# A change to a kernel

A Trainium2 kernel in raw Bass. Each change is traced through the code before it is run; then its result is given, and at the end why.

## The inputs

From the reference program:

~~~python
kernel_name = 'mk_dlrm_tower_d1_rec_r8_92f896'
~~~

The reference program's inputs, by name, type and shape:

~~~text
dense_ctx: float32 [512, 16]
ids: int32 [512, 39]
tbl_0: float32 [125000, 16]
tbl_1: float32 [1000, 16]
tbl_2: float32 [1000, 16]
tbl_3: float32 [125000, 16]
tbl_4: float32 [125000, 16]
tbl_5: float32 [1000, 16]
tbl_6: float32 [1250, 16]
tbl_7: float32 [125000, 16]
tbl_8: float32 [12500, 16]
tbl_9: float32 [125000, 16]
tbl_10: float32 [125000, 16]
tbl_11: float32 [125000, 16]
tbl_12: float32 [125000, 16]
tbl_13: float32 [1000, 16]
tbl_14: float32 [125000, 16]
tbl_15: float32 [1250, 16]
tbl_16: float32 [1250, 16]
tbl_17: float32 [1250, 16]
tbl_18: float32 [1000, 16]
tbl_19: float32 [125000, 16]
tbl_20: float32 [12500, 16]
tbl_21: float32 [1250, 16]
tbl_22: float32 [1250, 16]
tbl_23: float32 [125000, 16]
tbl_24: float32 [12500, 16]
tbl_25: float32 [12500, 16]
tbl_26: float32 [1250, 16]
tbl_27: float32 [1250, 16]
tbl_28: float32 [1250, 16]
tbl_29: float32 [12500, 16]
tbl_30: float32 [1250, 16]
tbl_31: float32 [1000, 16]
tbl_32: float32 [1000, 16]
tbl_33: float32 [1250, 16]
tbl_34: float32 [125000, 16]
tbl_35: float32 [125000, 16]
tbl_36: float32 [1000, 16]
tbl_37: float32 [12500, 16]
tbl_38: float32 [1250, 16]
W_top1: float32 [272, 512]
b_top1: float32 [512]
W_top2: float32 [512, 256]
b_top2: float32 [256]
W_top3: float32 [256, 1]
L0_rec_W1: float32 [128, 39, 39]
L0_rec_b1: float32 [128]
L0_rec_W2: float32 [128, 128, 39]
L0_rec_b2: float32 [128]
~~~

## The kernel

This version passes the check below.

~~~python
from contextlib import ExitStack
import concourse.bass as bass
from concourse import mybir
F32 = mybir.dt.float32
F32R = mybir.dt.float32r
I32 = mybir.dt.int32
ALU = mybir.AluOpType
ACT = mybir.ActivationFunctionType
AX = mybir.AxisListType
P = 128
M = 39
D = 16
S = 128
STACK = 3
ROWS = STACK * M
SHIFTS = (M + 1) // 2
PAIR_TILES = -(-SHIFTS // STACK)
WINDOW = M + STACK * PAIR_TILES - 1
LAST_ROWS = (SHIFTS - STACK * (PAIR_TILES - 1)) * M
CD = 4
CW = CD * P
FIELDS_IN_BANK = 4
BANKS = -(-M // FIELDS_IN_BANK)
SHORT = BANKS * FIELDS_IN_BANK - M
SLOTS = CD * BANKS
OWNER = "VSSVSSVSVS"
RING = {"V": 2, "S": 4}
V_BANKS, S_BANKS = OWNER.count("V"), OWNER.count("S")
TILE_ACCS = V_BANKS * FIELDS_IN_BANK - SHORT
ACCS = CD * TILE_ACCS
SUMS = 2 + FIELDS_IN_BANK + FIELDS_IN_BANK
POOL_SUMS = 2
LAST_BANK = POOL_SUMS + FIELDS_IN_BANK
PRODUCT_AT = [4 * t + 2 for t in range(PAIR_TILES)]
PAIR_AT = [4 * t + 6 for t in range(PAIR_TILES)]
SCALARS_AT = 1
X1_COPY_AT = 33
X1_SPLIT_AT = 36
TURN_AT = 18
TURN_COPY_AT = 21
FOLD_AT = 6
def fields_of(slot):
    width = FIELDS_IN_BANK - SHORT if slot == 0 else FIELDS_IN_BANK
    first = FIELDS_IN_BANK * slot - (SHORT if slot > 0 else 0)
    return first, width
def nth(slot):
    k, own = divmod(slot, BANKS)
    return k * OWNER.count(OWNER[own]) + OWNER[:own].count(OWNER[own])
def accs_before(slot):
    k, own = divmod(slot, V_BANKS)
    return k * TILE_ACCS + own * FIELDS_IN_BANK - (SHORT if own else 0)
def after(engine, semaphore, value):
    if isinstance(value, int) and value <= 0:
        return
    engine.wait_ge(semaphore, value)
def build(nc, ids, tables, ctx_t, w1_a, w1_b, b1, w2_t, b2, ident,
          w_top1, b_top1, w_top2, b_top2, w_top3, x0_rows, out):
    B = ids.shape[0]
    TILES = B // P
    CHUNKS_IN_TILE = D // CD
    CHUNKS = TILES * CHUNKS_IN_TILE
    PAIRS = CHUNKS // 2
    N1, N2 = w_top1.shape[1], w_top2.shape[1]
    T1, T2 = N1 // P, N2 // P
    CTX = ctx_t.shape[0]
    with ExitStack() as ctx:
        def sb(name, shape, dt=F32):
            return ctx.enter_context(nc.sbuf_tensor(name, shape, dt))
        def psum(name, shape, dt=F32):
            return ctx.enter_context(nc.psum_tensor(name, shape, dt))
        def sem(name):
            return ctx.enter_context(nc.semaphore(name))
        idx_all = sb("idx_all", [P, TILES, M], I32)
        ident_f = sb("ident_f", [P, P])
        w1_sym = sb("w1_sym", [ROWS, PAIR_TILES, S])
        w1_other = sb("w1_other", [ROWS, PAIR_TILES, S])
        w2_f = sb("w2_f", [S, M * S])
        w2_hi = sb("w2_hi", [S, M * S], F32R)
        w2_lo = sb("w2_lo", [S, M * S], F32R)
        b1_col = sb("b1_col", [S, 1])
        b2_rows = sb("b2_rows", [P, S])
        wt1 = sb("wt1", [P, 2, N1])
        wt1_ctx = sb("wt1_ctx", [CTX, N1])
        wt2 = sb("wt2", [P, T1, N2])
        wt3 = sb("wt3", [P, T2])
        bt1 = sb("bt1", [P, T1])
        bt2 = sb("bt2", [P, T2])
        ctx_sb = sb("ctx_sb", [CTX, B])
        gathered = sb("gathered", [P, M, TILES * D])
        staged = [sb(f"staged{i}", [P, CD, M]) for i in range(2)]
        x0_chunk = [sb(f"x0_chunk{i}", [P, CD, M]) for i in range(2)]
        x0_t = [sb(f"x0_t{i}", [2 * M, CW // 2]) for i in range(2)]
        plain = [sb(f"plain{i}", [ROWS, CW]) for i in range(2)]
        rotated = [sb(f"rotated{i}", [ROWS, PAIR_TILES, CW]) for i in range(2)]
        x1 = sb("x1", [S, CW])
        x1_hi = [sb(f"x1_hi{i}", [S, CW], F32R) for i in range(2)]
        x1_lo = [sb(f"x1_lo{i}", [S, CW], F32R) for i in range(2)]
        prods = [sb(f"prods{i}", [P, S_BANKS - 1, FIELDS_IN_BANK * S]) for i in range(2)]
        pool_sum = sb("pool_sum", [P, 3, FIELDS_IN_BANK * S])
        sums = [sb(f"sums{i}", [P, SUMS, S]) for i in range(2)]
        x2 = sb("x2", [P, 2, S])
        p1_chunk = sb("p1_chunk", [S, CHUNKS * P])
        p2_chunk = sb("p2_chunk", [P, CHUNKS * S])
        p1_t = sb("p1_t", [S, B])
        p2 = sb("p2", [P, TILES, S])
        p2_t = sb("p2_t", [S, B])
        h1 = w2_f[:, 0:T1 * B].rearrange("p (t b) -> p t b", t=T1)
        h2 = w2_f[:, T1 * B:(T1 + T2) * B].rearrange("p (t b) -> p t b", t=T2)
        y_row = sb("y_row", [1, B])
        y_bank = {o: [psum(f"y_bank_{o}{i}", [P, FIELDS_IN_BANK * S]) for i in range(RING[o])] for o in "VS"}
        turn_bank = psum("turn_bank", [P, CW])
        x1_bank = psum("x1_bank", [P, CW])
        h1_bank = [turn_bank, x1_bank, *y_bank["V"]]
        p2_bank, *h2_bank, row_bank = y_bank["S"]
        ids_in = sem("ids_in")
        w1_in = sem("w1_in")
        ident_in = sem("ident_in")
        w2_in = sem("w2_in")
        b2_in = sem("b2_in")
        top_in = sem("top_in")
        rows_in = [sem(f"rows_in{i}") for i in range(TILES)]
        out_sent = sem("out_sent")
        w1_zeroed = sem("w1_zeroed")
        w1_done = sem("w1_done")
        w2_hi_done = sem("w2_hi_done")
        w2_lo_done = sem("w2_lo_done")
        x0_staged = sem("x0_staged")
        x0_done = sem("x0_done")
        turned = sem("turned")
        turn_copied = sem("turn_copied")
        x0_sent = sem("x0_sent")
        first_in = [sem(f"first_in{t}") for t in range(PAIR_TILES + 1)]
        rotated_in = [sem(f"rotated_in{i}") for i in range(2)]
        product_done = sem("product_done")
        pairs_done = sem("pairs_done")
        x1_done = sem("x1_done")
        x1_used = sem("x1_used")
        y_full = {o: sem(f"y_full_{o}") for o in "VS"}
        acc_done = sem("acc_done")
        prods_done = sem("prods_done")
        pool_step = sem("pool_step")
        fold_step = sem("fold_step")
        p1_done = sem("p1_done")
        p2_done = sem("p2_done")
        p2_turned = sem("p2_turned")
        p2_t_done = sem("p2_t_done")
        h1_full = sem("h1_full")
        h1_done = sem("h1_done")
        h2_full = sem("h2_full")
        h2_done = sem("h2_done")
        row_full = sem("row_full")
        y_done = sem("y_done")
        POOL_STEPS = 4
        SENT = 4 * 16
        LAST_POOL = POOL_STEPS
        def chunk_pairs(engine, chunk):
            for half in range(2):
                chunk(half, half)
            with engine.Fori(1, PAIRS - 1) as pair:
                for half in range(2):
                    chunk(pair * 2 + half, half)
            for half in range(2):
                chunk(CHUNKS - 2 + half, half)
        def exists(c):
            return not (isinstance(c, int) and c >= CHUNKS)
        block = ctx.enter_context(nc.Block())
        @block.sync
        def _(sp):
            sp.dma_start(idx_all[:], ids.rearrange("(t p) f -> p t f", p=P)).then_inc(ids_in, 16)
            sp.dma_start(ident_f[:], ident).then_inc(ident_in, 16)
            sp.dma_start(w1_sym[:], w1_a).then_inc(w1_in, 16)
            sp.dma_start(w1_other[:], w1_b).then_inc(w1_in, 16)
            sp.dma_start(b1_col[:], b1.rearrange("(s a) -> s a", a=1)).then_inc(w1_in, 16)
            sp.dma_start(w2_f[:], w2_t).then_inc(w2_in, 16)
            sp.dma_start(b2_rows[:], b2.rearrange("(a s) -> a s", a=1).broadcast_to([P, S])).then_inc(b2_in, 16)
            sp.dma_start(wt1[:], w_top1[0:2 * P, :].rearrange("(t p) n -> p t n", p=P)).then_inc(top_in, 16)
            sp.dma_start(wt1_ctx[:], w_top1[2 * P:2 * P + CTX, :]).then_inc(top_in, 16)
            sp.dma_start(wt2[:], w_top2.rearrange("(t p) n -> p t n", p=P)).then_inc(top_in, 16)
            sp.dma_start(wt3[:], w_top3).then_inc(top_in, 16)
            sp.dma_start(bt1[:], b_top1).then_inc(top_in, 16)
            sp.dma_start(bt2[:], b_top2).then_inc(top_in, 16)
            sp.dma_start(ctx_sb[:], ctx_t).then_inc(top_in, 16)
            def windows(half, first, step, count):
                base = x0_rows[half, first:first + 1, :]
                return bass.AP(tensor=base.tensor, offset=base.offset, ap=[[CW, M], [step * CW, count], [1, CW]])
            def rotate(c, half):
                sp.wait_ge(turn_copied, c + 1)
                for odd in range(2):
                    dims = x0_rows[half].rearrange("f (pair odd b) -> odd f pair b", odd=2, b=P)[odd]
                    own = x0_t[half][odd * M:(odd + 1) * M, :].rearrange("f (pair b) -> f pair b", b=P)
                    sp.dma_start(dims[0:M], own).then_inc(x0_sent, 16)
                    sp.dma_start(dims[M:WINDOW], own[0:WINDOW - M]).then_inc(x0_sent, 16)
                sp.wait_ge(x0_sent, (c + 1) * SENT)
                first = isinstance(c, int) and c == 0
                for shift in range(STACK):
                    rows = slice(shift * M, (shift + 1) * M)
                    sp.dma_start(plain[half][rows, :], x0_rows[half, 0:M, :]
                                 ).then_inc(first_in[PAIR_TILES] if first else rotated_in[half], 16)
                    if not first:
                        sp.dma_start(rotated[half][rows, :, :], windows(half, shift, STACK, PAIR_TILES)
                                     ).then_inc(rotated_in[half], 16)
                if first:
                    for t in range(PAIR_TILES):
                        for shift in range(STACK):
                            rows = slice(shift * M, (shift + 1) * M)
                            at = STACK * t + shift
                            sp.dma_start(rotated[half][rows, t, :], x0_rows[half, at:at + M, :]
                                         ).then_inc(first_in[t], 16)
            for half in range(2):
                rotate(half, half)
            with sp.Fori(1, PAIRS) as pair:
                for half in range(2):
                    rotate(pair * 2 + half, half)
            sp.wait_ge(y_done, 1)
            sp.dma_start(out.rearrange("b a -> a b"), y_row[:]).then_inc(out_sent, 16)
            sp.wait_ge(out_sent, 16)
        TOP_DMAS = 7
        @block.gpsimd
        def _(pool):
            def gather(tile, field):
                nc.gpsimd.indirect_dma_start(
                    out=gathered[:, field, tile * D:(tile + 1) * D], out_offset=None, in_=tables[field],
                    in_offset=bass.IndirectOffsetOnAxis(ap=idx_all[:, tile, field:field + 1], axis=0),
                ).then_inc(rows_in[tile], 16)
            def stage(c):
                pool.wait_ge(rows_in[c // CHUNKS_IN_TILE], 16 * M)
                after(pool, turned, c - 1)
                after(pool, x0_done, c - 1)
                nc.gpsimd.tensor_copy(staged[c % 2][:], gathered[:, :, c * CD:(c + 1) * CD].rearrange("p f d -> p d f")
                                      ).then_inc(x0_staged, 1)
            def sum_products(n, k):
                bank = prods[k % 2]
                total = sums[k % 2][:, POOL_SUMS:LAST_BANK, :].rearrange("p a s -> p (a s)")
                step = n * POOL_STEPS
                pool.wait_ge(prods_done, n * S_BANKS + 2)
                nc.gpsimd.tensor_tensor(pool_sum[:, 0], bank[:, 0], bank[:, 1], ALU.add).then_inc(pool_step, 1)
                pool.wait_ge(prods_done, n * S_BANKS + 4)
                nc.gpsimd.tensor_tensor(pool_sum[:, 1], bank[:, 2], bank[:, 3], ALU.add).then_inc(pool_step, 1)
                pool.wait_ge(pool_step, step + 2)
                nc.gpsimd.tensor_tensor(pool_sum[:, 2], pool_sum[:, 0], pool_sum[:, 1], ALU.add).then_inc(pool_step, 1)
                pool.wait_ge(prods_done, n * S_BANKS + 5)
                pool.wait_ge(pool_step, step + 3)
                after(pool, fold_step, n * 2 - 3)
                nc.gpsimd.tensor_tensor(total, pool_sum[:, 2], bank[:, 4], ALU.add).then_inc(pool_step, 1)
            def issued_by(n):
                if n < 0:
                    return M
                tile, at = divmod(n + D - LEAD, D)
                if tile == 0:
                    return M + EARLY + -(-(M - EARLY) * (at - D + LEAD + 1) // LEAD)
                return min(TILES * M, M * (tile + 1) + -(-M * (at + 1) // D))
            LEAD = 9
            EARLY = 22
            pool.wait_ge(ids_in, 16)
            for field in range(M):
                gather(0, field)
            stage(0)
            stage(1)
            issued = M
            for g in range(issued, issued + EARLY):
                gather(*divmod(g, M))
            issued += EARLY
            for n in range(TILES * D):
                upto = issued_by(n)
                for g in range(issued, upto):
                    gather(*divmod(g, M))
                issued = upto
                sum_products(n, n % CD)
                if n % CD == 0 and n // CD + 2 < CHUNKS:
                    stage(n // CD + 2)
        @block.tensor
        def _(pe):
            def turn(c, half):
                pe.wait_ge(x0_staged, c + 1)
                after(pe, turn_copied, c)
                for k in range(0, CD, 2):
                    last = nc.tensor.transpose(turn_bank[0:2 * M, k // 2 * P:(k // 2 + 1) * P],
                                               staged[half][:, k:k + 2, :].rearrange("p d f -> p (d f)"), ident_f[:])
                last.then_inc(turned, 1)
            def contract_pairs(c, half, t):
                if t == 0:
                    after(pe, x1_done, c * 2)
                pe.wait_ge(product_done, c * PAIR_TILES + (t + 1))
                rows = LAST_ROWS if t == PAIR_TILES - 1 else ROWS
                nc.tensor.matmul(x1_bank[:], w1_sym[0:rows, t, :], rotated[half][0:rows, t, :],
                                 start=(t == 0), stop=(t == PAIR_TILES - 1)).then_inc(pairs_done, 1)
            def chunk(c, half):
                pe.wait_ge(x1_done, c * 2 + 2)
                pe.wait_ge(x1_used, c * 2 + 1)
                for slot in range(SLOTS):
                    if exists(c + 2) and slot == TURN_AT:
                        turn(c + 2, half)
                    if exists(c + 1) and slot in PAIR_AT:
                        contract_pairs(c + 1, 1 - half, PAIR_AT.index(slot))
                    k, own = divmod(slot, BANKS)
                    first, width = fields_of(own)
                    cols = slice(first * S, (first + width) * S)
                    hi = x1_hi[half][:, k * P:(k + 1) * P]
                    lo = x1_lo[half][:, k * P:(k + 1) * P]
                    o = OWNER[own]
                    y = y_bank[o][nth(slot) % RING[o]][:, 0:width * S]
                    if o == "V":
                        after(pe, acc_done, c * ACCS + accs_before(nth(slot) - RING[o] + 1))
                    else:
                        after(pe, prods_done, c * (CD * S_BANKS) + (nth(slot) - RING[o] + 1))
                    nc.tensor.matmul(y, hi, w2_hi[:, cols], start=True, stop=False)
                    nc.tensor.matmul(y, hi, w2_lo[:, cols], start=False, stop=False)
                    nc.tensor.matmul(y, lo, w2_hi[:, cols], start=False, stop=True).then_inc(y_full[o], 1)
            pe.wait_ge(ident_in, 16)
            turn(0, 0)
            turn(1, 1)
            pe.wait_ge(w1_done, 1)
            for t in range(PAIR_TILES):
                contract_pairs(0, 0, t)
            pe.wait_ge(w2_hi_done, 1)
            pe.wait_ge(w2_lo_done, 1)
            chunk_pairs(pe, chunk)
            pe.wait_ge(top_in, 16 * TOP_DMAS)
            pe.wait_ge(p1_done, 1)
            for t in range(T1):
                cols = slice(t * P, (t + 1) * P)
                nc.tensor.matmul(h1_bank[t][:], wt1[:, 0, cols], p1_t[:], start=True, stop=False)
                nc.tensor.matmul(h1_bank[t][:], wt1_ctx[:, cols], ctx_sb[:], start=False, stop=False)
            pe.wait_ge(p2_done, 1)
            for b in range(TILES):
                last = nc.tensor.transpose(p2_bank[:, b * P:(b + 1) * P], p2[:, b, :], ident_f[:])
            last.then_inc(p2_turned, 1)
            pe.wait_ge(p2_t_done, 1)
            for t in range(T1):
                nc.tensor.matmul(h1_bank[t][:], wt1[:, 1, t * P:(t + 1) * P], p2_t[:],
                                 start=False, stop=True).then_inc(h1_full, 1)
            for t in range(T1):
                pe.wait_ge(h1_done, t + 1)
                for u in range(T2):
                    last = nc.tensor.matmul(h2_bank[u][:], wt2[:, t, u * P:(u + 1) * P], h1[:, t, :],
                                            start=(t == 0), stop=(t == T1 - 1))
                    if t == T1 - 1:
                        last.then_inc(h2_full, 1)
            for u in range(T2):
                pe.wait_ge(h2_done, u + 1)
                last = nc.tensor.matmul(row_bank[0:1, :], wt3[:, u:u + 1], h2[:, u, :],
                                        start=(u == 0), stop=(u == T2 - 1))
            last.then_inc(row_full, 1)
        @block.scalar
        def _(act):
            def scalars(c, half):
                act.wait_ge(x0_staged, c + 1)
                after(act, acc_done, (c - 1) * ACCS)
                after(act, prods_done, (c - 1) * (CD * S_BANKS))
                nc.scalar.activation(x0_chunk[half][:], staged[half][:], ACT.Copy).then_inc(x0_done, 1)
            def copy_turned(c, half):
                act.wait_ge(turned, c + 1)
                after(act, x0_sent, (c - 1) * SENT)
                nc.scalar.activation(x0_t[half][:], turn_bank[0:2 * M, 0:CW // 2], ACT.Copy).then_inc(turn_copied, 1)
            def finish_x1(c, half):
                act.wait_ge(pairs_done, (c + 1) * PAIR_TILES)
                after(act, x1_used, c * 2)
                nc.scalar.activation(x1[:], x1_bank[:], ACT.Relu, bias=b1_col[:]).then_inc(x1_done, 1)
                nc.scalar.activation(x1_hi[half][:], x1_bank[:], ACT.Relu, bias=b1_col[:]).then_inc(x1_done, 1)
            def chunk(c, half):
                act.wait_ge(x0_done, c + 1)
                for slot in range(SLOTS):
                    if exists(c + 2) and slot == TURN_COPY_AT:
                        copy_turned(c + 2, half)
                    if exists(c + 1):
                        if slot == SCALARS_AT:
                            scalars(c + 1, 1 - half)
                        if slot == X1_COPY_AT:
                            finish_x1(c + 1, 1 - half)
                    k, own = divmod(slot, BANKS)
                    if OWNER[own] != "S":
                        continue
                    first, width = fields_of(own)
                    bank = OWNER[:own].count("S")
                    act.wait_ge(y_full["S"], c * (CD * S_BANKS) + (nth(slot) + 1))
                    if bank == 0:
                        after(act, pool_step, (c * CD + (k - 1)) * POOL_STEPS)
                    if bank < S_BANKS - 1:
                        to = prods[k % 2][:, bank]
                    else:
                        after(act, fold_step, (c * CD + k) * 2 - 3)
                        to = sums[k % 2][:, LAST_BANK:SUMS, :].rearrange("p a s -> p (a s)")
                    for f in range(width):
                        last = nc.scalar.activation(
                            to[:, f * S:(f + 1) * S], y_bank["S"][nth(slot) % RING["S"]][:, f * S:(f + 1) * S],
                            ACT.Copy, scale=x0_chunk[half][:, k, first + f:first + f + 1])
                    last.then_inc(prods_done, 1)
            act.wait_ge(w2_in, 16)
            nc.scalar.activation(w2_hi[:], w2_f[:], ACT.Copy).then_inc(w2_hi_done, 1)
            act.wait_ge(w1_in, 48)
            copy_turned(0, 0)
            copy_turned(1, 1)
            scalars(0, 0)
            finish_x1(0, 0)
            chunk_pairs(act, chunk)
            act.wait_ge(top_in, 16 * TOP_DMAS)
            for t in range(T1):
                act.wait_ge(h1_full, t + 1)
                nc.scalar.activation(h1[:, t, :], h1_bank[t][:], ACT.Relu, bias=bt1[:, t:t + 1]).then_inc(h1_done, 1)
            for u in range(T2):
                act.wait_ge(h2_full, u + 1)
                nc.scalar.activation(h2[:, u, :], h2_bank[u][:], ACT.Relu, bias=bt2[:, u:u + 1]).then_inc(h2_done, 1)
        @block.vector
        def _(dve):
            def multiply_pairs(c, half, t):
                if isinstance(c, int) and c == 0:
                    dve.wait_ge(first_in[PAIR_TILES], 16 * STACK)
                    dve.wait_ge(first_in[t], 16 * STACK)
                else:
                    dve.wait_ge(rotated_in[half], (c + half) * (16 * STACK))
                pairs = rotated[half][:, t, :]
                nc.vector.tensor_tensor(pairs, pairs, plain[half][:], ALU.mult).then_inc(product_done, 1)
            def split_x1(c, half):
                dve.wait_ge(x1_done, c * 2 + 2)
                nc.vector.tensor_tensor(x1_lo[half][:], x1[:], x1_hi[half][:].bitcast(F32),
                                        ALU.subtract).then_inc(x1_used, 1)
                nc.vector.tensor_reduce(p1_chunk[:, bass.ds(c * P, P)], x1[:].rearrange("h (d b) -> h b d", d=CD),
                                        AX.X, ALU.add).then_inc(x1_used, 1)
            def fold(c, k):
                n = c * CD + k
                here = p2_chunk[:, bass.ds(c * S, S)]
                dve.wait_ge(pool_step, n * POOL_STEPS + LAST_POOL)
                dve.wait_ge(prods_done, n * S_BANKS + S_BANKS)
                dve.wait_ge(acc_done, c * ACCS + (k + 1) * TILE_ACCS)
                nc.vector.tensor_reduce(x2[:, k % 2, :], sums[k % 2][:].rearrange("p a s -> p s a"),
                                        AX.X, ALU.add).then_inc(fold_step, 1)
                dve.wait_ge(fold_step, n * 2 + 1)
                if k == 0:
                    nc.vector.tensor_scalar(here, x2[:, k % 2, :], 0.0, None, ALU.max).then_inc(fold_step, 1)
                else:
                    nc.vector.scalar_tensor_tensor(out=here, in0=x2[:, k % 2, :], scalar=0.0, in1=here,
                                                   op0=ALU.max, op1=ALU.add).then_inc(fold_step, 1)
            def chunk(c, half):
                dve.wait_ge(x0_done, c + 1)
                for slot in range(SLOTS):
                    if exists(c + 1):
                        if slot in PRODUCT_AT:
                            multiply_pairs(c + 1, 1 - half, PRODUCT_AT.index(slot))
                        if slot == X1_SPLIT_AT:
                            split_x1(c + 1, 1 - half)
                    k, own = divmod(slot, BANKS)
                    if own == FOLD_AT:
                        if k > 0:
                            fold(c, k - 1)
                        elif not (isinstance(c, int) and c == 0):
                            fold(c - 1, CD - 1)
                    if OWNER[own] != "V":
                        continue
                    first, width = fields_of(own)
                    dve.wait_ge(y_full["V"], c * (CD * V_BANKS) + (nth(slot) + 1))
                    for f in range(width):
                        step = accs_before(nth(slot)) + f
                        y = y_bank["V"][nth(slot) % RING["V"]][:, f * S:(f + 1) * S]
                        x = x0_chunk[half][:, k, first + f:first + f + 1]
                        acc = sums[k % 2][:, (step - k * TILE_ACCS) % 2, :]
                        after(dve, acc_done, c * ACCS + (step - 1))
                        if own == 0 and f == 0:
                            after(dve, fold_step, (c * CD + k) * 2 - 3)
                        if own == 0 and f == 1:
                            nc.vector.tensor_scalar(acc, y, x, None, ALU.mult).then_inc(acc_done, 1)
                        else:
                            start = own == 0 and f == 0
                            nc.vector.scalar_tensor_tensor(out=acc, in0=y, scalar=x, in1=b2_rows[:] if start else acc,
                                                           op0=ALU.mult, op1=ALU.add).then_inc(acc_done, 1)
            dve.wait_ge(w1_in, 48)
            nc.vector.memset(w1_other[0:M, 0, :], 0.0).then_inc(w1_zeroed, 1)
            dve.wait_ge(w1_zeroed, 1)
            nc.vector.tensor_tensor(w1_sym[:], w1_sym[:], w1_other[:], ALU.add).then_inc(w1_done, 1)
            dve.wait_ge(w2_hi_done, 1)
            nc.vector.tensor_tensor(w2_lo[:], w2_f[:], w2_hi[:].bitcast(F32), ALU.subtract).then_inc(w2_lo_done, 1)
            for t in range(PAIR_TILES):
                multiply_pairs(0, 0, t)
            split_x1(0, 0)
            dve.wait_ge(b2_in, 16)
            chunk_pairs(dve, chunk)
            dve.wait_ge(x1_used, CHUNKS * 2)
            nc.vector.tensor_reduce(p1_t[:].rearrange("h (t b) -> h t b", t=TILES),
                                    p1_chunk[:].rearrange("h (t q b) -> h t b q", t=TILES, b=P),
                                    AX.X, ALU.add).then_inc(p1_done, 1)
            fold(CHUNKS - 1, CD - 1)
            dve.wait_ge(fold_step, CHUNKS * CD * 2)
            nc.vector.tensor_reduce(p2[:], p2_chunk[:].rearrange("b (t q s) -> b t s q", t=TILES, s=S),
                                    AX.X, ALU.add).then_inc(p2_done, 1)
            dve.wait_ge(p2_turned, 1)
            nc.vector.tensor_copy(p2_t[:], p2_bank[:]).then_inc(p2_t_done, 1)
            dve.wait_ge(row_full, 1)
            nc.vector.tensor_copy(y_row[:], row_bank[0:1, :]).then_inc(y_done, 1)
def kernel(**inputs):
    import numpy as np
    import concourse.bacc as bacc
    from concourse.bass_utils import run_bass_kernel_spmd
    nc = bacc.Bacc("TRN2", target_bir_lowering=False, num_devices=1)
    arrays = {}
    def dram(name, array):
        array = np.ascontiguousarray(array)
        arrays[name] = array
        return nc.dram_tensor(name, array.shape, mybir.dt.from_np(array.dtype), kind="ExternalInput").ap()
    jj, h = np.divmod(np.arange(ROWS), M)
    shift = STACK * np.arange(PAIR_TILES)[None, :] + jj[:, None]
    here = np.broadcast_to(h[:, None], shift.shape)
    there = (here + shift) % M
    w1 = np.transpose(np.asarray(inputs["L0_rec_W1"]), (1, 2, 0))
    w2 = np.transpose(np.asarray(inputs["L0_rec_W2"]), (1, 2, 0)).reshape(S, M * S)
    def columns(name):
        return np.asarray(inputs[name]).reshape(-1, P).T
    table_names = [f"tbl_{f}" for f in range(M)]
    args = dict(
        ids=dram("ids", inputs["ids"]),
        tables=[dram(n, inputs[n]) for n in table_names],
        ctx_t=dram("ctx_t", np.transpose(np.asarray(inputs["dense_ctx"]))),
        w1_a=dram("w1_a", w1[here, there]), w1_b=dram("w1_b", w1[there, here]),
        b1=dram("b1", inputs["L0_rec_b1"]), w2_t=dram("w2_t", w2), b2=dram("b2", inputs["L0_rec_b2"]),
        ident=dram("ident", np.eye(P, dtype=np.float32)),
        w_top1=dram("w_top1", inputs["W_top1"]), b_top1=dram("b_top1", columns("b_top1")),
        w_top2=dram("w_top2", inputs["W_top2"]), b_top2=dram("b_top2", columns("b_top2")),
        w_top3=dram("w_top3", columns("W_top3")),
    )
    out = nc.dram_tensor("out", (inputs["ids"].shape[0], 1), F32, kind="ExternalOutput").ap()
    x0_rows = nc.dram_tensor("x0_rows", (2, WINDOW, CW), F32).ap()
    build(nc, x0_rows=x0_rows, out=out, **args)
    r = run_bass_kernel_spmd(nc, [arrays], core_ids=[0])
    return r.results[0]["out"]
~~~

## The check

Each version is built for the chip and then run in the instruction-level simulator with its race detector on. The run must end, and the outputs must be finite and agree with the reference within bounds. A version can fail by a data race, a semaphore race, a deadlock, NaN or inf, wrong values, a read of memory that it has not written, or a refusal by the build. The simulator fills memory that was never written with NaN and refuses most reads of bytes that still belong to an earlier tile.

## Change 1, to the kernel above

~~~diff
--- before.py
+++ after.py
@@ -24,20 +24,21 @@
 SHORT = BANKS * FIELDS_IN_BANK - M
 SLOTS = CD * BANKS
 OWNER = "VSSVSSVSVS"
-RING = {"V": 2, "S": 4}
+RING = {"V": 4, "S": 3}
 V_BANKS, S_BANKS = OWNER.count("V"), OWNER.count("S")
 TILE_ACCS = V_BANKS * FIELDS_IN_BANK - SHORT
 ACCS = CD * TILE_ACCS
 SUMS = 2 + FIELDS_IN_BANK + FIELDS_IN_BANK
 POOL_SUMS = 2
 LAST_BANK = POOL_SUMS + FIELDS_IN_BANK
-PRODUCT_AT = [4 * t + 2 for t in range(PAIR_TILES)]
+PRODUCT_AT = [4 * t + 1 for t in range(PAIR_TILES)]
 PAIR_AT = [4 * t + 6 for t in range(PAIR_TILES)]
-SCALARS_AT = 1
-X1_COPY_AT = 33
-X1_SPLIT_AT = 36
-TURN_AT = 18
-TURN_COPY_AT = 21
+SCALARS_AT = 7
+X1_COPY_AT = 32
+X1_SPLIT_AT = 34
+X1_SUM_AT = 38
+TURN_AT = 1
+TURN_COPY_AT = 3
 FOLD_AT = 6
 def fields_of(slot):
     width = FIELDS_IN_BANK - SHORT if slot == 0 else FIELDS_IN_BANK
@@ -108,10 +109,11 @@
         h2 = w2_f[:, T1 * B:(T1 + T2) * B].rearrange("p (t b) -> p t b", t=T2)
         y_row = sb("y_row", [1, B])
         y_bank = {o: [psum(f"y_bank_{o}{i}", [P, FIELDS_IN_BANK * S]) for i in range(RING[o])] for o in "VS"}
-        turn_bank = psum("turn_bank", [P, CW])
         x1_bank = psum("x1_bank", [P, CW])
-        h1_bank = [turn_bank, x1_bank, *y_bank["V"]]
-        p2_bank, *h2_bank, row_bank = y_bank["S"]
+        turn_bank = [x1_bank[0:2 * M, i * (CW // 2):(i + 1) * (CW // 2)] for i in range(2)]
+        h1_bank = y_bank["V"]
+        p2_bank, *h2_bank = y_bank["S"]
+        row_bank = x1_bank
         ids_in = sem("ids_in")
         w1_in = sem("w1_in")
         ident_in = sem("ident_in")
@@ -249,7 +251,7 @@
                 if tile == 0:
                     return M + EARLY + -(-(M - EARLY) * (at - D + LEAD + 1) // LEAD)
                 return min(TILES * M, M * (tile + 1) + -(-M * (at + 1) // D))
-            LEAD = 9
+            LEAD = 7
             EARLY = 22
             pool.wait_ge(ids_in, 16)
             for field in range(M):
@@ -260,26 +262,27 @@
             for g in range(issued, issued + EARLY):
                 gather(*divmod(g, M))
             issued += EARLY
+            stage(2)
             for n in range(TILES * D):
                 upto = issued_by(n)
                 for g in range(issued, upto):
                     gather(*divmod(g, M))
                 issued = upto
                 sum_products(n, n % CD)
-                if n % CD == 0 and n // CD + 2 < CHUNKS:
-                    stage(n // CD + 2)
+                if n % CD == CD - 1 and n // CD + 3 < CHUNKS:
+                    stage(n // CD + 3)
         @block.tensor
         def _(pe):
             def turn(c, half):
                 pe.wait_ge(x0_staged, c + 1)
-                after(pe, turn_copied, c)
+                after(pe, x1_done, c * 2 - 2)
                 for k in range(0, CD, 2):
-                    last = nc.tensor.transpose(turn_bank[0:2 * M, k // 2 * P:(k // 2 + 1) * P],
+                    last = nc.tensor.transpose(turn_bank[half][:, k // 2 * P:(k // 2 + 1) * P],
                                                staged[half][:, k:k + 2, :].rearrange("p d f -> p (d f)"), ident_f[:])
                 last.then_inc(turned, 1)
             def contract_pairs(c, half, t):
-                if t == 0:
-                    after(pe, x1_done, c * 2)
+                if t == 0 and exists(c + 1):
+                    pe.wait_ge(turn_copied, c + 2)
                 pe.wait_ge(product_done, c * PAIR_TILES + (t + 1))
                 rows = LAST_ROWS if t == PAIR_TILES - 1 else ROWS
                 nc.tensor.matmul(x1_bank[:], w1_sym[0:rows, t, :], rotated[half][0:rows, t, :],
@@ -351,7 +354,7 @@
             def copy_turned(c, half):
                 act.wait_ge(turned, c + 1)
                 after(act, x0_sent, (c - 1) * SENT)
-                nc.scalar.activation(x0_t[half][:], turn_bank[0:2 * M, 0:CW // 2], ACT.Copy).then_inc(turn_copied, 1)
+                nc.scalar.activation(x0_t[half][:], turn_bank[half], ACT.Copy).then_inc(turn_copied, 1)
             def finish_x1(c, half):
                 act.wait_ge(pairs_done, (c + 1) * PAIR_TILES)
                 after(act, x1_used, c * 2)
@@ -414,6 +417,7 @@
                 dve.wait_ge(x1_done, c * 2 + 2)
                 nc.vector.tensor_tensor(x1_lo[half][:], x1[:], x1_hi[half][:].bitcast(F32),
                                         ALU.subtract).then_inc(x1_used, 1)
+            def sum_x1(c):
                 nc.vector.tensor_reduce(p1_chunk[:, bass.ds(c * P, P)], x1[:].rearrange("h (d b) -> h b d", d=CD),
                                         AX.X, ALU.add).then_inc(x1_used, 1)
             def fold(c, k):
@@ -438,6 +442,8 @@
                             multiply_pairs(c + 1, 1 - half, PRODUCT_AT.index(slot))
                         if slot == X1_SPLIT_AT:
                             split_x1(c + 1, 1 - half)
+                        if slot == X1_SUM_AT:
+                            sum_x1(c + 1)
                     k, own = divmod(slot, BANKS)
                     if own == FOLD_AT:
                         if k > 0:
@@ -471,6 +477,7 @@
             for t in range(PAIR_TILES):
                 multiply_pairs(0, 0, t)
             split_x1(0, 0)
+            sum_x1(0)
             dve.wait_ge(b2_in, 16)
             chunk_pairs(dve, chunk)
             dve.wait_ge(x1_used, CHUNKS * 2)
~~~

### Trace

1. Hunks in order.
- RING becomes V 4, S 3; slot constants move: PRODUCT_AT 1,5,…,25; SCALARS_AT 7; X1_COPY_AT 32; X1_SPLIT_AT 34; new X1_SUM_AT 38; TURN_AT 1; TURN_COPY_AT 3.
- PSUM: `turn_bank` becomes two column halves of `x1_bank`; `h1_bank` is the four V banks; `p2_bank, *h2_bank` the three S banks; `row_bank = x1_bank`.
- LEAD 9 to 7, in `issued_by`.
- Pool: `stage(2)` before the loop; staging in the loop moves to `n % CD == 3`, chunk `n // CD + 3`.
- PE: `turn` waits on `x1_done >= 2c-2`; `contract_pairs` at t=0 waits on `turn_copied >= c+2`.
- ACT: `copy_turned` reads `turn_bank[half]`.
- DVE: the reduce into `p1_chunk` becomes `sum_x1`, called at slot 38 and in the prologue.

2. Constants: SHIFTS 20, PAIR_TILES 7, BANKS 10, SLOTS 40, TILE_ACCS 15, ACCS 60, S_BANKS 6. PSUM holds 4+3+1 = 8 banks of 512 fp32, exactly the 8 available. `p2_bank[:]` is copied into `p2_t` [S, B], so B = 512, TILES 4, CHUNKS 16. The old unpacking gave four h1 banks and two h2 banks; the new one gives four and two again.

3. Shared bank, prologue. Both halves of `turn_bank` lie in one 2 KiB bank, partitions 0..77: half 0 is columns 0..255, half 1 columns 256..511. The Trainium skill, "PSUM — Partial Sum Buffer", states that two engines on one bank and quadrant at once collide, even at disjoint columns. Is `turn(1, 1)` ordered with `copy_turned(0, 0)`?
- PE `turn(0, 0)`: waits `x0_staged >= 1`; `after(pe, x1_done, -2)` returns; two transposes into columns 0..255; `turned` = 1.
- PE `turn(1, 1)`: waits `x0_staged >= 2`; `after(pe, x1_done, 0)` returns since the value is 0; transposes into columns 256..511.
- ACT `copy_turned(0, 0)`: earlier waits are `w2_in`, `w1_in >= 48`; then `turned >= 1`, and `after(act, x0_sent, -64)` returns; it reads columns 0..255.
The removed line `after(pe, turn_copied, c)` gave, for c=1, a wait on `turn_copied >= 1`, which placed the PE write after this read. Now PE knows only `ident_in` and `x0_staged`, neither of which depends on ACT for stage(0) and stage(1) (`after(pool, turned, 0)` and `after(pool, x0_done, 0)` return). ACT waits for `turned >= 1`, not 2. Nothing orders the ScalarE read of bank `x1_bank`, quadrants 0–2, with the TensorE write to the same bank and quadrants. The bytes are disjoint; the bank conflict is unguarded on every schedule.

4. Shared bank, steady state. In chunk c, PE slot 1 runs `turn(c+2)`, waiting `x1_done >= 2c+2`: both activations of `finish_x1(c)`, the last readers of `x1_bank`. The previous copy, `copy_turned(c+1)`, was already awaited by `contract_pairs(c, t=0)` through `turn_copied >= c+2`. Slot 6 runs `contract_pairs(c+1, t=0)` with `turn_copied >= c+3`, which `copy_turned(c+2)` at ACT slot 3 supplies. In the prologue `contract_pairs(0, 0, 0)` waits `turn_copied >= 2`, covering both copies. For the last, `contract_pairs(15)` skips that wait; the readers are `finish_x1(14)`, covered by `pe.wait_ge(x1_done, c * 2 + 2)` = 30 at the head of chunk 14, and `copy_turned(15)`, covered by `turn_copied >= 16` in chunk 13. The accumulation opens with `start=True` and spans slots 6..30, with no transpose inside. Only the prologue pair stays open.

5. `staged` reuse. `stage(c)` waits `turned >= c-1` and `x0_done >= c-1`, the two readers of chunk c-2. `stage(2)` needs `turned >= 1`, `x0_done >= 1`, both from prologues that need only stage(0) and stage(1). `stage(3)` follows `sum_products(3, 3)` and needs `turn(1)` and `scalars(1)` (ACT chunk 0, slot 7); `turn(3)` sits in PE chunk 1, slot 1. `sum_products(3)` needs `prods_done >= 23`, from PE chunk 0. The last is `stage(15)` at n=51. No cycle forms.

6. Gathers with LEAD 7 (offset n+9). `stage(4)` at n=7 needs tile 1 complete. `issued_by(0)` = 61 + ceil(17·1/7) = 64; `issued_by(6)` = 61+17 = 78. `stage(8)` at n=23 needs 117: `issued_by(22)`: tile 1, at 15, 78+39 = 117. `stage(12)` at n=39 needs 156: `issued_by(38)` = 117+39 = 156. Each is issued one trip ahead.

7. `rotated[half]` and `plain[half]` overwrite. `rotate(c+2)` follows `turn_copied >= c+3`, hence `turned`, hence PE slot 1 of chunk c. The readers are `contract_pairs(c)` and `multiply_pairs(c)`. `turn(c+2)` waits `x1_done >= 2c+2`, and `finish_x1(c)` waited `pairs_done >= 7(c+1)`, each matmul behind its `product_done`. The DRAM `x0_rows[half]` reads of `rotate(c)` were awaited by `multiply_pairs(c)` in that chain. `x0_t` is guarded by the `x0_sent` wait in `copy_turned`. Closed by transitivity.

8. Rings. V: the wait is `accs_before(nth-3)`; nth=4 gives `accs_before(1)` = 3, the three fields of V slot 0 in bank 0. nth=0 gives `divmod(-3,4)` = (-1,1), -15+4-1 = -12, so 60c-12 = 48 of the previous chunk, the end of its V slot 12 (45+3), which used bank 0. Per chunk 16 mod 4 = 0 and 24 mod 3 = 0. S: `prods_done >= 24c + nth-2` is the count after slot nth-3. Both correct.

9. `scalars(c+1)` at ACT slot 7 writes `x0_chunk[1-half]` after `acc_done >= 60c` and `prods_done >= 24c`, the readers of chunk c-1; `stage(c+1)` was issued long before.

10. `x1`. `sum_x1(c+1)` has no wait of its own, but follows `split_x1(c+1)` and its `x1_done` wait on the DVE queue. `x1_used` still counts split then sum: 2c+1, 2c+2. `finish_x1(c+1)` waits `2c+2`; PE waits `2c+1` for `x1_lo`. `pairs_done` reaches its count at PE slot 30, before ACT slot 32.

11. Tail. The h1 matmuls write the four V banks after `p1_done`. That reduce follows every accumulation on the DVE queue but waits only on `x1_used >= 32`; the last `acc_done` instructions read V banks 2 and 3 as before for the two old banks, and the increment fires from a later instruction of an in-order queue. `p2_bank` and `h2_bank` writes follow `p2_done`, behind `fold` with `prods_done >= 384`. `row_bank` was last read by `finish_x1(15)`, awaited at the head of PE chunk 15.

12. Weighing. Counts, rings, gathers and steady-state sharing close, and no deadlock appears. The open fault is step 3: the transposes of `turn(1, 1)` and the read in `copy_turned(0, 0)` touch one bank and its quadrants with no semaphore between them, in the prologue, before anything else could fail. The bytes are disjoint, so a pass remains possible if only overlapping addresses or actual overlap in time are flagged. The forecast is a PSUM bank conflict reported as a data race.

Verdict before the run: it fails with a data race (chance of passing: 36 in 100).

### Result

The version failed with a data race.

~~~text
PsumBankConflict: PSUM bank conflict (core 0): Activation READ(x1_bank) and the earlier PE WRITE(x1_bank) both use PSUM bank 7, partitions 0-31, and nothing orders them: the earlier instruction is PE instruction #4 and engine Activation is only synchronized with PE instructions through #2.
Prior Instruction I-1329 :  PE Matmult out=[dt.float32@x1_bank_set+384:[[512, 78], [1, 128]]] in=[dt.float32@ident_f_set:[[128, 128], [1, 128]], dt.float32@staged1_set+78:[[156, 128], [1, 78]]] start_tensor_calc=True stop_tensor_calc=True is_transpose=True tile_size=(128, 128) tile_position=(0, 0)  update:S[turned]++1
Current Instruction I-2674 : ACT Activation wait:S[turned]>=1 out=[dt.float32@x0_t0_set:[[256, 78], [1, 256]]] in=[dt.float32@x1_bank_set:[[512, 78], [1, 256]], 0, 1, 0] func=ActivationFunctionType.Copy  update:S[turn_copied]++1
~~~

## Trying a fix

Step 3 found this fault: PE instruction #4 is the second transpose of `turn(1, 1)`, at column 384 of `x1_bank`, and the Activation is `copy_turned(0, 0)`, synchronized through #2. Restoring `after(pe, turn_copied, c)` beside the `x1_done` wait holds the write behind the read.

~~~diff
--- before.py
+++ after.py
@@ -276,4 +276,5 @@
             def turn(c, half):
                 pe.wait_ge(x0_staged, c + 1)
+                after(pe, turn_copied, c)
                 after(pe, x1_done, c * 2 - 2)
                 for k in range(0, CD, 2):
~~~

`turn(1, 1)` now waits for `turn_copied >= 1`, so its writes follow the read. `copy_turned(0, 0)` needs only `turn(0, 0)` and input loads, so no cycle forms. In later chunks `contract_pairs` has already waited for the same count, so the line adds nothing there. The remaining risk is a second fault behind the first, perhaps in the reassigned tail banks; the recount of their last readers finds them ordered, so a pass is likely. Chance of passing: 88 in 100.

The patched version passed the check.

The pass confirms that the wait orders the pair and that no second fault stops the check; the patched version was not run on a chip. The patch cures the fault. It gives up the overlap of `turn(1, 1)` with `copy_turned(0, 0)`. A wait for `turned >= 2` in `copy_turned(0, 0)` would order the pair the other way; that was not tried. No hunk was tested alone.

## Why change 1 failed

The deciding rule comes from the Trainium skill, "PSUM — Partial Sum Buffer": two engines on one bank and quadrant collide even at disjoint columns. Before the change, `turn_bank` was a bank of its own and `after(pe, turn_copied, c)` held each transpose behind the previous copy. A chip would be harmed when the two overlap in time: that page reports error status 1004 and mostly wrong data for the colliding reader.

The trace in hindsight. Step 3 decided it and holds. The result settles the doubt of step 12: the checker flags unordered use of one bank and quadrant at disjoint bytes. Step 11 leaned on queue order, since the reduce behind `p1_done` waits only on `x1_used >= 32`; the patched version keeps these lines.

To carry over. When a change folds two PSUM tensors or two buffer halves into one bank, check that every two accesses by different engines to that bank and quadrant are ordered by semaphores, directly or through a chain, disjoint columns included. Evaluate replaced waits on the first trips, where `after` with a value of 0 or less emits nothing.
